# A change to a kernel

A Trainium2 kernel in raw Bass. Each change is traced through the code before it is run; then its result is given, and at the end why.

## The inputs

The reference program's inputs, by name, type and shape:

~~~text
L0_attn_hidden_states: float32 [2, 512, 256]
L0_attn_Wq: float32 [256, 2048]
L0_attn_Wk: float32 [256, 2048]
L0_attn_Wv: float32 [256, 2048]
L0_attn_Wo: float32 [2048, 256]
L0_attn_bo: float32 [256]
L0_ffn_router_w: float32 [256, 8]
L0_ffn_gate_w: float32 [8, 256, 256]
L0_ffn_up_w: float32 [8, 256, 256]
L0_ffn_down_w: float32 [8, 256, 256]
L0_ffn_shared_gate_w: float32 [256, 256]
L0_ffn_shared_up_w: float32 [256, 256]
L0_ffn_shared_down_w: float32 [256, 256]
L1_attn_Wqkv: float32 [256, 384]
L1_attn_bqkv: float32 [384]
L1_attn_Wo: float32 [256, 256]
L1_attn_bo: float32 [256]
L1_ffn_router_w: float32 [256, 8]
L1_ffn_gate_w: float32 [8, 256, 256]
L1_ffn_up_w: float32 [8, 256, 256]
L1_ffn_down_w: float32 [8, 256, 256]
L1_ffn_shared_gate_w: float32 [256, 256]
L1_ffn_shared_up_w: float32 [256, 256]
L1_ffn_shared_down_w: float32 [256, 256]
~~~

## The kernel

This version passes the check below. Parts that the changes do not touch are left out, as marked.

~~~python
from contextlib import ExitStack
import concourse.bass as bass
from concourse import mybir
F32 = mybir.dt.float32
F32R = mybir.dt.float32r
BF16 = mybir.dt.bfloat16
I32 = mybir.dt.int32
U32 = mybir.dt.uint32
ALU = mybir.AluOpType
ACT = mybir.ActivationFunctionType
AX = mybir.AxisListType
P = 128
B, S, D = 2, 512, 256
NT = B * S // P
TB = S // P
KC = D // P
EPS = 1e-5
# ... lines 18 to 20 left out
CH = SL // P
# ... lines 22 to 31 left out
NQ, NKV, HD = 32, 8, 8
# ... lines 33 to 38 left out
NG = B * NKV
SCALE = float(1.0 / HD ** 0.5)
def build(nc, a, out, phases=4):
    ctx = ExitStack()
    with ctx:
        def sem(name):
            return ctx.enter_context(nc.semaphore(name))
        arena_at = [0]
        names = {}
        def at(name, shape, dt, where):
            n = 1
            for d in shape[1:]:
                n *= d
            size = n * (2 if dt == BF16 else 4)
            t = nc.alloc_sbuf_tensor_at(name, shape, dt, offset=where[0])
            where[0] += (size + 31) // 32 * 32
            assert where[0] <= LIMIT, (name, where[0], LIMIT, here[0])
            return t
# ... lines 57 to 59 left out
        here = [(base + 31) // 32 * 32]
        x = at("x", [P, NT, D], F32, here)
        in_xn = [here[0]]
        xn = at("xn", [P, NT, D], F32, here)
        in_xT = [here[0]]
        xT = at("xT", [P, KC, B * S], F32, here)
        in_y, l1_in_y = [here[0]], [here[0]]
        y = at("y", [P, NT, D], F32, here)
        ident = at("ident", [P, P], F32, here)
        identb = at("identb", [P, P], BF16, here)
        ones = at("ones", [P, P], F32, here)
        onesb = at("onesb", [P, P], BF16, here)
        below = at("below", [P, P], BF16, here)
        same_head = at("same_head", [P, P], F32, here)
        pick_r = at("pick_r", [P, CH, P], F32R, here)
        up_to = at("up_to", [P, E, E], F32, here)
        rows_at = at("rows_at", [P, NT], F32, here)
        tile_no = at("tile_no", [P, 16], F32, here)
        rank_key = at("rank_key", [P, E], F32, here)
# ... lines 79 to 87 stand in the diff
        zeros = at("zeros", [P, D], F32, here)
        router = [at(f"router{l}", [P, KC, 32], F32, here) for l in range(2)]
        shared_gu = at("shared_gu", [P, KC, 2 * F], F32, here)
        shared_d = at("shared_d", [P, FC, D], F32, here)
        l0 = [here[0]]
        xT_hi = at("xT_hi", [P, KC, B * S], F32R, in_xT)
        xT_lo = at("xT_lo", [P, KC, B * S], F32R, in_y)
        xn_hi = at("xn_hi", [P, NT, D], F32R, l0)
        xn_lo = at("xn_lo", [P, NT, D], F32R, l0)
        wk_f, wq_f, wv_f = (at(n, [P, KC, SL], F32, l0) for n in ("wk_f", "wq_f", "wv_f"))
        wo_f = at("wo_f", [P, CH, D], F32, l0)
        wk_hi, wk_lo, wq_hi, wq_lo = (at(n, [P, KC, SL], F32R, l0) for n in ("wk_hi", "wk_lo", "wq_hi", "wq_lo"))
        k_hi = [at(f"k_hi{b}", [P, TB, SL], F32R, l0) for b in range(B)]
        k_lo = [at(f"k_lo{b}", [P, TB, SL], F32R, l0) for b in range(B)]
        kx = at("kx", [P, KC, SL], F32, l0)
# ... lines 103 to 108 left out
        kvo_hi = [at(f"kvo_hi{b}", [P, CH, D], F32R, l0) for b in range(B)]
        kvo_lo = [at(f"kvo_lo{b}", [P, CH, D], F32R, l0) for b in range(B)]
# ... lines 111 to 116 left out
        me = [here[0]]
        w_gu = at("w_gu", [P, E, KC, 2 * F], F32, me)
        in_wd = me[0]
        w_d = at("w_d", [P, E, FC, D], F32, me)
        y_shared = at("y_shared", [P, NT, D], F32, me)
        xg = [at(f"xg{i}", [P, D], F32, me) for i in range(4)]
        xgT = [at(f"xgT{i}", [P, KC, P], F32, me) for i in range(2)]
# ... lines 124 to 145 left out
        l1 = [here[0]]
        l1_first = [l1[0]]
        rest0 = [at(f"rest0_{i}", [P, TB, KEND], F32, l1) for i in range(2)]
        ks0 = at("ks0", [P, TB, NKV, 2, P], BF16, l1)
# ... lines 150 to 153 left out
        part = [[at(f"part{b}_{i}", [P, TB, KEND], BF16, l1) for i in range(3)] for b in range(B)]
        oT = at("oT", [P, S], F32, l1)
        kT = [at(f"kT{b}", [P, NKV, 2, S], BF16, l1) for b in range(B)]
        assert l1[0] >= me[0]
        qs = [at(f"qs{b}", [P, TB, NQ, HW], BF16, l1) for b in range(B)]
        ks1 = at("ks1", [P, TB, NKV, 2, P], BF16, l1)
        vals = at("vals", [P, NT, NKV, VW], F32, l1)
        bqkv = at("bqkv", [P, QKV], F32, l1)
        wqkv = at("wqkv", [P, KC, QKV], F32, l1)
        wo1 = at("wo1", [P, KC, D], F32, l1)
# ... lines 164 to 170 left out
        att = xn
        psum = ctx.enter_context(nc.psum_tensor("psum", [P, 8 * 512], F32))
        ps = [psum[:, i * 512:(i + 1) * 512] for i in range(8)]
        sorted_x = [nc.dram_tensor(f"sorted_x{l}", [NR * P, D], F32).ap() for l in range(2)]
        sorted_y = [nc.dram_tensor(f"sorted_y{l}", [NR * P, D], F32).ap() for l in range(2)]
        x_loaded = sem("x_loaded")
        small_loaded = sem("small_loaded")
# ... lines 178 to 184 stand in the diff
        last_summed = sem("last_summed")
        stored = sem("stored")
        w_loaded = {n: sem(f"w_loaded_{n}") for n in ("k", "q", "v", "o")}
        w_hi_ready, w_lo_ready = ({n: sem(f"w_{p}_{n}") for n in "kq"} for p in ("hi", "lo"))
        split_hi, split_lo, xT_lo_ready = sem("split_hi"), sem("split_lo"), sem("xT_lo_ready")
        product = sem("product")
        act_done, dve_done = sem("act_done"), sem("dve_done")
        ksum_ready = sem("ksum_ready")
        rec_ready = sem("rec_ready")
        q_hi_ready, q_lo_ready = sem("q_hi_ready"), sem("q_lo_ready")
        out_done = sem("out_done")
        y_ready = sem("y_ready")
        pool_chain = sem("pool_chain")
        act_chain = sem("act_chain")
        def trio(name):
            return [sem(f"{name}{l}") for l in range(2)]
# ... lines 201 to 206 left out
        xg_loaded = [[sem(f"xg_loaded{l}_{i}") for i in range(4)] for l in range(2)]
# ... lines 208 to 210 left out
        yr_stored = [[sem(f"yr_stored{l}_{i}") for i in range(4)] for l in range(2)]
        gathered = [[sem(f"gathered{l}_{half}") for half in range(2)] for l in range(2)]
        qkv_made, qkv_ready, turn_copied = (sem(n) for n in ("qkv_made", "qkv_ready", "turn_copied"))
        q_stacked, k_stacked = trio("q_stacked"), trio("k_stacked")
        ks0_consts, l1_consts, l1_loaded, part_ready = sem("ks0_consts"), sem("l1_consts"), sem("l1_loaded"), sem("part_ready")
        turned = sem("turned")
# ... lines 217 to 223 stand in the diff
            nc.tensor.matmul(o, lhs[0], rhs[1], start=False, stop=False, **kw)
            return nc.tensor.matmul(o, lhs[1], rhs[0], start=False, stop=stop, **kw)
        ORDER = [("K", b, t) for b in range(B) for t in range(TB)]
        ORDER += [("Q", 0, j) for j in range(CH)] + [("G", 0, c) for c in range(KC)] + [("S", 0, 0)]
        ORDER += [("KV", 0, 0)] + [("G", 1, c) for c in range(KC)] + [("N", 0, 0), ("S", 1, 0)]
# ... lines 229 to 242 left out
        def bank(n):
            return ps[ORDER.index(n) % BANKS]
        acc = [[ps[4 + 2 * b + i] for i in range(2)] for b in range(B)]
        NORMS = 8
        def load(eng, dst, src, s):
            return eng.dma_start(dst, src).then_inc(s, 16)
        def sync_program(sp):
            xv = a["L0_attn_hidden_states"].rearrange("b (t p) d -> p (b t) d", p=P)
            for half in range(2):
                load(sp, x[:, half * TB:(half + 1) * TB, :], xv[:, half * TB:(half + 1) * TB, :], x_loaded)
# ... lines 253 to 279 left out
            for t in range(NT):
                sp.wait_ge(x_summed, (phases - 1) * NT + t + 1)
# ... lines 282 to 302 left out
        def sp_moe(sp, l):
            pre = f"L{l}_ffn_"
            shared_loads(sp, l)
            sp.wait_ge(y_ready, (2 * l + 1) * NT)
# ... lines 307 to 324 left out
        def gpsimd_program(pool):
            g = nc.gpsimd
            count = [0]
            def link(ins):
                count[0] += 1
                ins.then_inc(pool_chain, 1)
                pool.wait_ge(pool_chain, count[0])
            g.memset(zeros[:], 0.0).then_inc(consts, 1)
            g.memset(ones[:], 1.0).then_inc(consts, 1)
            g.memset(mhalf[:], -0.5).then_inc(consts, 1)
# ... lines 335 to 342 stand in the diff
            link(g.memset(pick[:], 0.0))
            g.affine_select(out=pick[:], in_=pick[:], compare_op=ALU.not_equal, fill=1.0, base=0,
                            pattern=[[-32, CH], [-1, 2], [0, P // 2]], channel_multiplier=1).then_inc(consts, 1)
# ... lines 346 to 351 left out
            g.iota(rank_key[:], pattern=[[-1, E]], base=E, **kw).then_inc(consts, 1)
            g.memset(onesb[:], 1.0).then_inc(consts, 1)
            for l in range(2):
# ... lines 355 to 376 stand in the diff
            g.memset(ks[1][:].bitcast(F32), 0.0).then_inc(l1_consts, 1)
            for b in range(B):
                g.memset(qs[b][:, :, :, MAXAT:HW].bitcast(F32), 0.0).then_inc(l1_consts, 1)
# ... lines 380 to 384 left out
        def pool_l0(pool, link):
# ... lines 386 to 394 left out
            for half in range(2):
                sl = slice(half * TB, (half + 1) * TB)
                pool.wait_ge(split_hi, half + 1)
                g.tensor_tensor(xn_lo[:, sl], xn[:, sl], xn_hi[:, sl].bitcast(F32), ALU.subtract).then_inc(split_lo, 1)
            weight_lo("q", 0)
            for s in range(NS):
                for b in range(B):
# ... lines 402 to 405 left out
                    link(g.tensor_tensor(ksum_t[:], hi[:, 0:2], hi[:, 2:4], ALU.add))
                    link(g.tensor_tensor(rest_of(lo)[0], lo[:, 0], lo[:, 1], ALU.add))
                    link(g.tensor_tensor(ksum_t[:, 1], ksum_t[:, 0], ksum_t[:, 1], ALU.add))
                    link(g.tensor_tensor(ksum_t[:, 0], lo[:, 2], lo[:, 3], ALU.add))
                    link(g.tensor_tensor(ksum_t[:, 0], ksum_t[:, 0], ksum[:], ALU.add))
                    g.tensor_tensor(ksum[:], ksum_t[:, 0], ksum_t[:, 1], ALU.add).then_inc(ksum_ready, 1)
# ... lines 412 to 414 left out
        def rest_of(_):
            return [ksum[:]]
        def pool_moe(pool, l):
# ... lines 418 to 420 left out
            for t in range(NT):
                pool.wait_ge(scaled[l], t + 1)
                g.indirect_dma_start(sorted_x[l][:, :], bass.IndirectOffsetOnAxis(ap=slot[:, t:t + 1], axis=0),
                                     xn[:, t, :], None).then_inc(scattered[l], 16)
            if l == 0 and phases > 2:
# ... lines 426 to 432 left out
        def vector_program(dve):
            v = nc.vector
            count = [0]
            def link(ins):
                count[0] += 1
                ins.then_inc(dve_chain, 1)
                dve.wait_ge(dve_chain, count[0])
            def mark(ins):
                count[0] += 1
                ins.then_inc(dve_chain, 1)
            def settle():
                dve.wait_ge(dve_chain, count[0])
            dve.wait_ge(consts, 4)
            v.tensor_copy(identb[:], ident[:]).then_inc(const_casts, 1)
            for i in range(2):
# ... lines 448 to 453 stand in the diff
                settle()
                for t in tiles:
# ... lines 456 to 482 stand in the diff
                v.tensor_tensor(xT_lo[:, :, cols], ps[i][:].rearrange("p (c n) -> p c n", c=KC),
                                xT_hi[:, :, cols].bitcast(F32), ALU.subtract).then_inc(xT_lo_ready, 1)
            for half in range(2):
                dve.wait_ge(x_loaded, 32)
                stats(x, half)
            for half in range(2):
                dve.wait_ge(xn_ready, (half + 1) * TB)
                sl = slice(half * TB, (half + 1) * TB)
                v.tensor_copy(xn_hi[:, sl], xn[:, sl]).then_inc(split_hi, 1)
# ... lines 492 to 501 left out
            def l0_y(b):
                dve.wait_ge(out_done, b + 1)
                for t in range(b * TB, (b + 1) * TB):
                    v.tensor_tensor(y[:, t, :], acc[b][t % TB // 2][:, t % 2 * D:(t % 2 + 1) * D], bo0[:],
# ... lines 506 to 512 stand in the diff
            def q_low(b, j):
                dve.wait_ge(q_hi_ready, (s * B + b) * CH + j + 1)
                v.tensor_tensor(q_lo[b][:, j], q[b][:, j], q_hi[b][:, j].bitcast(F32), ALU.subtract).then_inc(q_lo_ready, 1)
            for n in ORDER:
# ... lines 517 to 524 left out
                if kind == "K":
                    if s:
                        dve.wait_ge(ksum_ready, (s - 1) * B + b + 1)
                    ins = v.scalar_tensor_tensor(k_lo[b][:, i], pt[:], 0.0, k_hi[b][:, i].bitcast(F32),
                                                 ALU.max, ALU.subtract)
                elif kind == "S":
                    ins = v.tensor_tensor(nk[b][:, :, 0:2], pt[:].rearrange("p (j m) -> p j m", j=CH)[:, :, 0:2],
                                          same_head[:, 0:P:HC].unsqueeze(1).to_broadcast([P, CH, 2]), ALU.mult)
                elif kind == "KV":
                    ins = v.tensor_tensor(kv[b][:], pt[:].rearrange("p (j m) -> p j m", j=CH),
                                          same_head[:].unsqueeze(1).to_broadcast([P, CH, P]), ALU.mult)
# ... lines 536 to 543 left out
                elif kind == "KVO":
                    ins = v.tensor_tensor(kvo_lo[b][:, 2 * i:2 * i + 2], pt[:].rearrange("p (j m) -> p j m", j=2),
                                          kvo_hi[b][:, 2 * i:2 * i + 2].bitcast(F32), ALU.subtract)
                else:
                    ins = v.tensor_tensor(q[b][:, i], q[b][:, i], pt[:], ALU.mult)
                ins.then_inc(dve_done, 1)
# ... lines 550 to 554 left out
        def dve_moe(dve, link, l):
            v = nc.vector
            dve.wait_ge(logits_made[l], 1)
            v.tensor_copy(lgT[:], ps[6][:, 0:2 * P]).then_inc(lgT_ready[l], 1)
# ... lines 559 to 587 left out
            for t in range(NT):
                v.tensor_scalar(xn[:, t, :], xn[:, t, :], score[:, t:t + 1], None, ALU.mult).then_inc(scaled[l], 1)
            link(v.tensor_tensor(past[:], tile_no[:].unsqueeze(2).to_broadcast([P, 16, E]),
                                 tiles_end[:].unsqueeze(1).to_broadcast([P, 16, E]), ALU.is_ge))
            link(v.tensor_reduce(expert_f[:], past[:], AX.X, ALU.add))
            link(v.tensor_scalar(expert_f[:], expert_f[:], float(E - 1), None, ALU.min))
            v.tensor_copy(expert[:], expert_f[:]).then_inc(expert_ready[l], 1)
            for i in range(NU + 2):
                if i < NU:
# ... lines 597 to 599 left out
                    v.tensor_tensor(h[i % 2][:], sg[i % 2][:], ps[2 + i % 2][:, F:2 * F], ALU.mult).then_inc(h_ready[l], 1)
                if i >= 2:
# ... lines 602 to 604 left out
                    if r is not None and r >= 4:
                        dve.wait_ge(yr_stored[l][r % 4], 16 * (r // 4))
                    dst = y_shared[:, shared_tile(u), :] if r is None else yr[r % 4][:]
                    v.tensor_copy(dst, ps[6 + u % 2][:, 0:D]).then_inc(yr_ready[l], 1)
            dve.wait_ge(yr_ready[l], NU)
            def moe_y(half):
                dve.wait_ge(gathered[l][half], 16 * TB)
                for t in range(half * TB, (half + 1) * TB):
                    v.tensor_tensor(y[:, t, :], y[:, t, :], y_shared[:, t, :], ALU.add).then_inc(y_ready, 1)
            return moe_y
        def scalar_program(act):
            def turn(p, i):
                act.wait_ge(xT_made, 4 * p + i + 1)
                cols = slice(i * 256, (i + 1) * 256)
                dst = xT_hi if p == 0 else xT
                nc.scalar.activation(dst[:, :, cols], ps[i][:].rearrange("p (c n) -> p c n", c=KC),
                                     ACT.Copy).then_inc(xT_ready, 1)
            def weight_hi(n, s):
                full, hi = {"k": (wk_f, wk_hi), "q": (wq_f, wq_hi)}[n]
                if s:
                    act.wait_ge(product, made(s - 1, (n.upper(), 1, TB - 1)))
                    act.wait_ge(w_lo_ready[n], s)
                act.wait_ge(w_loaded[n], 16 * (s + 1))
# ... lines 628 to 637 stand in the diff
            def complete(p):
# ... lines 639 to 645 stand in the diff
            weight_hi("k", 0)
            weight_hi("q", 0)
            for i in range(4):
                turn(0, i)
            for s in range(NS):
                for n in ORDER:
                    kind, b, i = n
                    pt = bank(n)
                    if n in BY_ACT:
# ... lines 655 to 659 left out
                        elif kind == "G":
                            nc.scalar.activation(kx[:, i], pt[:], ACT.Copy).then_inc(act_done, 1)
# ... lines 662 to 665 left out
                        else:
                            nc.scalar.activation(kvo_hi[b][:, 2 * i:2 * i + 2],
                                                 pt[:].rearrange("p (j m) -> p j m", j=2), ACT.Copy).then_inc(act_done, 1)
                    elif kind == "BC":
                        act.wait_ge(dve_done, dve_through(s, n))
                        nc.scalar.activation(q_hi[b][:, i], q[b][:, i], ACT.Copy).then_inc(q_hi_ready, 1)
# ... lines 672 to 675 left out
            for p in range(1, phases):
# ... lines 677 to 682 left out
                if p == 1 and phases > 2:
                    act.wait_ge(gu_made[0], NU)
                    nc.scalar.activation(ks0[:].bitcast(F32).rearrange("p t g v n -> p (t g v n)").rearrange(
                        "p (r d) -> p r d", d=D), zeros[:].unsqueeze(1).to_broadcast([P, TB * NKV * P // D, D]),
                        ACT.Copy).then_inc(ks0_consts, 1)
                    act.wait_ge(ks0_consts, 1)
                    for ver in range(2):
                        at_ = ver * HW + MAXAT
                        nc.scalar.activation(ks0[:, :, :, ver, at_:at_ + 3], ones[:, 0:TB * NKV * 3].rearrange(
                            "p (t g i) -> p t g i", t=TB, g=NKV), ACT.Copy).then_inc(ks0_consts, 1)
            complete(phases - 1)
        def act_moe(act, l):
            act.wait_ge(best_ready[l], 1)
            nc.scalar.activation(score[:], best[:], ACT.Sigmoid).then_inc(score_ready[l], 1)
            for i in range(-2, NU + 1):
                if 0 <= i < NU:
# ... lines 699 to 701 left out
                    nc.scalar.activation(sg[i % 2][:], ps[2 + i % 2][:, 0:F], ACT.Silu).then_inc(silu_ready[l], 1)
                if 1 <= i:
# ... lines 704 to 707 left out
                    nc.scalar.activation(hT[u % 2][:], ps[4 + u % 2][:, 0:F].rearrange("p (c n) -> p c n", c=FC),
                                         ACT.Copy).then_inc(hT_ready[l], 1)
                r = i + 2 - NSF
                if 0 <= r < NR:
# ... lines 712 to 714 left out
                    nc.scalar.activation(xgT[r % 2][:], ps[r % 2][:, 0:D].rearrange("p (c n) -> p c n", c=KC),
                                         ACT.Copy).then_inc(xgT_ready[l], 1)
        def tensor_program(pe):
            mm = nc.tensor.matmul
            def turn_x(p):
                if p == 0:
                    pe.wait_ge(consts, 4)
                for i in range(4):
                    for t in (2 * i, 2 * i + 1):
                        pe.wait_ge(xn_ready, NT * p + t + 1)
# ... lines 725 to 738 left out
        def pe_slice(pe, s):
            mm = nc.tensor.matmul
# ... lines 741 to 746 left out
            for pos, n in enumerate(ORDER):
# ... lines 748 to 783 left out
                elif kind == "KV":
                    pe.wait_ge(w_loaded["v"], 16 * (s + 1))
                    pe.wait_ge(act_done, act_through(s, ("G", b, KC - 1)))
# ... lines 787 to 820 left out
        def pe_moe(pe, l):
            mm = nc.tensor.matmul
            if l == 0:
                pe.wait_ge(small_loaded, SMALL)
            pe.wait_ge(y_ready, (2 * l + 1) * NT)
# ... lines 826 to 864 left out
            def turn_h(u):
# ... lines 866 to 868 left out
                for c in range(FC):
                    last = nc.tensor.transpose(ps[4 + u % 2][:, c * P:(c + 1) * P], h[u % 2][:, c * P:(c + 1) * P], ident[:])
                last.then_inc(hT_made[l], 1)
            def turn_rows(r):
# ... lines 873 to 875 left out
                for c in range(KC):
                    last = nc.tensor.transpose(ps[r % 2][:, c * P:(c + 1) * P], xg[r % 4][:, c * P:(c + 1) * P], ident[:])
                last.then_inc(xgT_made[l], 1)
            def down(u):
# ... lines 880 to 887 left out
                for c in range(FC):
                    w = shared_d[:, c] if r is None else w_d[:, bass.ds(experts[r], 1), c, :]
                    last = mm(ps[6 + u % 2][:, 0:D], hT[u % 2][:, c], w, start=(c == 0), stop=(c == FC - 1))
                last.then_inc(d_made[l], 1)
            experts = {}
            for i in range(NU + 2):
# ... lines 894 to 904 left out
                            experts[k] = pe.value_load(expert[0:1, k:k + 1], min_val=0, max_val=E - 1)
                    turn_rows(r)
                if i >= 2:
# ... lines 908 to 913 stand in the diff
            items = []
            if c < TB:
                items.append(("k", 0, TB + c))
            if c in K1_AT:
                items.append(("k", 1, K1_AT.index(c)))
            if c % TB == 0 and c // TB + 1 < NG:
                items.append(("q1", 0, c // TB + 1))
            if c % TB == 1 and 0 <= (c - 5) // TB < NG:
                items.append(("q2", 0, (c - 5) // TB))
            if c % TB == 2 and 0 <= (c - 14) // TB < NG:
                items.append(("o", 0, (c - 14) // TB))
            return items
        END = STEPS + 12
# ... lines 927 to 931 left out
        def turn_bank(n):
            return ps[(7, 5, 6, 7, 5)[n] if n < len(FIRST) else 7]
        LAST_IN_BANK = {3: 0, 4: 1, 5: 3}
        def wait_read(eng, what):
            if what[0] == "o":
                eng.wait_ge(att_ready, BY_READER["dve"].index(what) + 1)
            else:
                eng.wait_ge(turn_copied, BY_READER["act"].index(what) + 1)
        def act_l1(act):
            def copy_turn(what):
# ... lines 942 to 944 left out
                if kind == "k":
                    half, t = i // TB, i % TB
                    dst, src = kT[b][:, half * 4:half * 4 + 4, :, t * P:(t + 1) * P], turned_.rearrange(
                        "p (g w n) -> p g w n", g=4, w=2)
                else:
                    dst, src = (qT1 if kind == "q1" else qT2)[i % 2][:], turned_.rearrange("p (i n) -> p i n", i=2)
                nc.scalar.activation(dst, src, ACT.Copy).then_inc(turn_copied, 1)
# ... lines 952 to 960 left out
            for c in range(END):
# ... lines 962 to 964 left out
                if 0 <= d < STEPS:
                    if d >= 3:
                        act.wait_ge(av_done, d - 2)
                for j in range(GH):
                    if j == 2:
                        for what in turns_at(c):
                            if what[0] != "o":
                                copy_turn(what)
# ... lines 973 to 982 stand in the diff
            at_, n = QUERY_AT[i]
            nh = heads.stop - heads.start
            dst = qs[b][:, t, heads, at_ * HD:(at_ + n) * HD].rearrange("p h (n d) -> p h n d", d=HD)
            src = part[b][i][:, t, heads.start * HD:heads.stop * HD].rearrange(
                "p (h d) -> p h d", d=HD).unsqueeze(2).to_broadcast([P, nh, n, HD])
            if eng is nc.scalar:
                return eng.activation(dst, src, ACT.Copy)
            return eng.tensor_copy(dst, src)
# ... lines 991 to 994 left out
        def pool_l1_loop(pool, link):
            g = nc.gpsimd
            b = 1
            def split(k, tiles, cols):
                i = k // 2
                src = qkv[:, b * TB + tiles.start:b * TB + tiles.stop, cols] if i == 0 else rest[b][i - 1][:, tiles, cols]
                if k % 2 == 0:
                    link(g.tensor_copy(part[b][i][:, tiles, cols], src))
                else:
                    link(g.tensor_tensor(rest[b][i][:, tiles, cols], src, part[b][i][:, tiles, cols], ALU.subtract))
            work = [lambda k=k: split(k, slice(0, TB), slice(NQ * HD, KEND)) for k in range(5)]
            work += [lambda ver=ver, at_=at_, i=i: stack_keys(g, b, ver, at_, i).then_inc(k_stacked[b], 1)
                     for ver in range(2) for at_, i in enumerate(KEY_PARTS)]
            work += [lambda k=k, t=t: split(k, slice(t, t + 1), slice(0, NQ * HD)) for t in range(TB) for k in range(5)]
# ... lines 1009 to 1013 left out
            for n in range(NG):
# ... lines 1015 to 1017 left out
                bb, gg = n // NKV, n % NKV
                pool.wait_ge(max_read, (n + 1) * TB * 2)
# ... lines 1020 to 1026 left out
        def pe_l1(pe):
            mm = nc.tensor.matmul
# ... lines 1029 to 1037 left out
            def turn(what):
# ... lines 1039 to 1041 left out
                into = turn_bank(n)
# ... lines 1043 to 1047 left out
                elif kind == "k":
                    pe.wait_ge(k_stacked[b], 2 * len(KEY_PARTS))
                    half, t = i // TB, i % TB
# ... lines 1051 to 1053 left out
                else:
                    b, g = i // NKV, i % NKV
                    pe.wait_ge(q_stacked[b], 3 * TB * (2 if b == 0 and g >= NKV // 2 else 1))
                    if kind == "q2":
                        pe.wait_ge(max_ready, i + 1)
                    for k in range(2):
                        for t in range(TB):
                            last = nc.tensor.transpose(
                                into.bitcast(BF16)[:, (k * TB + t) * P:(k * TB + t + 1) * P],
                                qs[b][:, t, GH * g + 2 * k:GH * g + 2 * k + 2, :].rearrange("p h w -> p (h w)"), identb[:])
                last.then_inc(turned, 1)
            def scores1(c, i):
                n, t = c // TB, c % TB
                b, g = n // NKV, n % NKV
                if 2 * c + i >= 2:
                    pe.wait_ge(max_read, 2 * c + i - 1)
                if t == 0 and i == 0:
                    wait_read(pe, ("q1", 0, n))
                    if g in (0, NKV // 2):
                        wait_read(pe, ("k", b, TB - 1 if g == 0 else 2 * TB - 1))
                for ver in range(2):
                    last = mm(ps[2 * i + ver], qT1[n % 2][:, i, t * P:(t + 1) * P], kT[b][:, g, ver, :],
                              start=True, stop=True)
                last.then_inc(s1_made, 1)
            def scores2(d, i):
                n, kc = d // TB, d % TB
                b, g = n // NKV, n % NKV
                if kc == 0 and i == 0:
                    wait_read(pe, ("q2", 0, n))
                for ver in range(2):
# ... lines 1084 to 1086 left out
                    mm(ps[4 + ver], kT[b][:, g, ver, kc * P:(kc + 1) * P], qT2[n % 2][:, i, :], start=True,
                       stop=True).then_inc(s2_made, 1)
            def weigh(d):
                n, kc = d // TB, d % TB
                b, g = n // NKV, n % NKV
                pe.wait_ge(exp_ready, (d + 1) * GH)
                if kc == 0 and n:
                    pe.wait_ge(oT_ready, n)
                for j in range(GH):
# ... lines 1096 to 1101 stand in the diff
            for c in range(END):
                d = c - LAG
                if c < STEPS:
                    scores1(c, 0)
                if 0 <= d < STEPS:
# ... lines 1107 to 1109 left out
                if 0 <= d - 1 < STEPS and (d - 1) % TB:
                    weigh(d - 1)
                if c < STEPS:
                    scores1(c, 1)
                if 0 <= d < STEPS:
# ... lines 1115 to 1138 stand in the diff
                dve.wait_ge(qkv_made, t + 1)
                v.tensor_tensor(qkv[:, t, :], ps[QKV_BANK[t]][:, 0:QKV], bqkv[:], ALU.add).then_inc(qkv_ready, 1)
            for t in range(TB):
                take(t)
            dve.wait_ge(qkv_ready, TB)
            keys = slice(NQ * HD, KEND)
            src = qkv[:, 0:TB, keys]
            for i in range(3):
                link(v.tensor_copy(part[0][i][:, :, keys], src))
                if i < 2:
                    link(v.tensor_tensor(rest[0][i][:, :, keys], src, part[0][i][:, :, keys], ALU.subtract))
                    src = rest[0][i][:, :, keys]
# ... lines 1151 to 1155 left out
            def query_step(hh, k):
                i, cols = k // 2, slice(HALVES[hh].start * HD, HALVES[hh].stop * HD)
                src = qkv[:, 0:TB, cols] if i == 0 else rest[0][i - 1][:, :, cols]
                if k % 2 == 0:
                    v.tensor_copy(part[0][i][:, :, cols], src).then_inc(part_ready, 1)
                    dve.wait_ge(part_ready, 3 * hh + i + 1)
                else:
                    link(v.tensor_tensor(rest[0][i][:, :, cols], src, part[0][i][:, :, cols], ALU.subtract))
# ... lines 1164 to 1168 left out
            mark(v.tensor_copy(vals[:, :, :, 0:HD], qkv[:, :, KEND:QKV].rearrange("p t (g d) -> p t g d", d=HD)))
            settle()
            def maximum(c, i):
# ... lines 1172 to 1175 left out
                v.tensor_reduce(mx[n % 2][:, t, 2 * i:2 * i + 2], psum[:, i * 1024:(i + 1) * 1024].rearrange(
                    "p (h n) -> p h n", h=2), AX.X, ALU.max, negate=True).then_inc(max_read, 1)
            def outputs(n):
                b, g = n // NKV, n % NKV
                dve.wait_ge(turned, turn_no(("o", 0, n)))
                o = ps[7].rearrange("p (t h w) -> p t h w", t=TB, h=GH)
                link(v.reciprocal(dn[:], o[:, :, :, HD]))
                for t in range(TB):
                    ins = v.tensor_tensor(
                        xn[:, b * TB + t, g * GH * HD:(g + 1) * GH * HD].rearrange("p (h d) -> p h d", d=HD),
                        o[:, t, :, 0:HD], dn[:, t, :].unsqueeze(2).to_broadcast([P, GH, HD]), ALU.mult)
                    if t < TB - 1:
# ... lines 1188 to 1193 stand in the diff
                    dve.wait_ge(av_done, (n + 1) * TB)
                    v.tensor_copy(oT[:], ps[6]).then_inc(oT_ready, 1)
                if c < STEPS:
                    maximum(c, 0)
                if c < STEPS:
                    maximum(c, 1)
                if c % TB == 2 and 0 <= (c - 14) // TB < NG:
# ... lines 1201 to 1210 stand in the diff
            sync_program(eng)
        @block.gpsimd
        def _(eng):
            gpsimd_program(eng)
        @block.vector
        def _(eng):
            vector_program(eng)
        @block.scalar
        def _(eng):
            scalar_program(eng)
        @block.tensor
        def _(eng):
# ... lines 1223 to 1228 left out
def kernel(**inputs):
# ... lines 1230 to 1238 left out
    out = nc.dram_tensor("out_x", (B, S, D), F32, kind="ExternalOutput").ap()
# ... lines 1240 to 1242 left out
~~~

## The check

Each version is built for the chip and then run in the instruction-level simulator with its race detector on. The run must end, and the outputs must be finite and agree with the reference within bounds. A version can fail by a data race, a semaphore race, a deadlock, NaN or inf, wrong values, a read of memory that it has not written, or a refusal by the build. The simulator fills memory that was never written with NaN and refuses most reads of bytes that still belong to an earlier tile.

## Change 1, to the kernel above

~~~diff
--- before.py
+++ after.py
@@ -79,9 +79,9 @@
         mhalf = at("mhalf", [P, NT], F32, here)
         stat = at("stat", [P, NT, 6], F32, here)
         mv = at("mv", [P, NT, 2], F32, here)
-        var = at("var", [P, NT], F32, here)
+        var = [at(f"var{i}", [P, NT], F32, here) for i in range(2)]
         nmean = [at(f"nmean{i}", [P, NT], F32, here) for i in range(2)]
-        rstd = at("rstd", [P, NT], F32, here)
+        rstd = [at(f"rstd{i}", [P, NT], F32, here) for i in range(2)]
         shift = [at(f"shift{i}", [P, NT], F32, here) for i in range(2)]
         bo0 = at("bo0", [P, D], F32, here)
         bo1 = at("bo1", [P, D], F32, here)
@@ -178,7 +178,7 @@
         consts = sem("consts")
         const_casts = sem("const_casts")
         zeroed = sem("zeroed")
-        var_ready, rstd_ready = sem("var_ready"), sem("rstd_ready")
+        var_ready, rstd_ready = ([sem(f"{n}_{of}") for of in "xy"] for n in ("var_ready", "rstd_ready"))
         dve_chain = sem("dve_chain")
         xn_ready, xT_made, xT_ready = sem("xn_ready"), sem("xT_made"), sem("xT_ready")
         x_summed = sem("x_summed")
@@ -217,7 +217,8 @@
         s1_made, max_read, max_ready = sem("s1_made"), sem("max_read"), sem("max_ready")
         s2_made, exp_ready = sem("s2_made"), sem("exp_ready")
         av_done, oT_ready, o_made, att_ready = sem("av_done"), sem("oT_ready"), sem("o_made"), sem("att_ready")
-        attT_made, attT_ready, proj_made = sem("attT_made"), sem("attT_ready"), sem("proj_made")
+        attT_made, proj_made = sem("attT_made"), sem("proj_made")
+        att0_copied, att1_copied = sem("att0_copied"), sem("att1_copied")
         block = ctx.enter_context(nc.Block())
         def split_mm(o, lhs, rhs, start, stop, **kw):
             nc.tensor.matmul(o, lhs[0], rhs[0], start=start, stop=False, **kw)
@@ -335,8 +336,8 @@
             link(g.memset(ident[:], 0.0))
             g.affine_select(out=ident[:], in_=ident[:], compare_op=ALU.not_equal, fill=1.0, base=0,
                             pattern=[[-1, P]], channel_multiplier=1).then_inc(consts, 1)
-            for n in range(2):
-                pool_rstd(pool, n)
+            for half in range(2):
+                pool_rstd(pool, 0, 0, half)
             link(g.memset(below[:], 1.0))
             g.affine_select(out=below[:], in_=below[:], compare_op=ALU.is_gt, fill=0.0, base=0,
                             pattern=[[1, P]], channel_multiplier=-1).then_inc(consts, 1)
@@ -355,22 +356,24 @@
                 g.memset(router[l][:], 0.0).then_inc(consts, 1)
             pool_l0(pool, link)
             for p in range(1, phases):
-                for n in range(4 * p - 2, 4 * p + 2):
-                    pool_rstd(pool, n)
+                norms = [(1, p - 1, 0), (1, p - 1, 1), (0, p, 0), (0, p, 1)]
+                for of, block_, half in norms if p != 3 else [norms[i] for i in (0, 2, 1, 3)]:
+                    pool_rstd(pool, of, block_, half)
                 if p == 2:
                     pool_l1_loop(pool, link)
                 if p != 2:
                     pool_moe(pool, p // 2)
-            for n in range(4 * phases - 2, 4 * phases):
-                pool_rstd(pool, n)
-        def pool_rstd(pool, n):
-            half = slice((n % 2) * TB, (n % 2 + 1) * TB)
+            for half in range(2):
+                pool_rstd(pool, 1, phases - 1, half)
+        def pool_rstd(pool, of, p, half):
+            sl = slice(half * TB, (half + 1) * TB)
+            n = 2 * p + half
             pool.wait_ge(consts, 3)
-            pool.wait_ge(var_ready, 2 * (n + 1))
-            nc.gpsimd.tensor_tensor(rstd[:, half], var[:, half], mhalf[:, half], ALU.pow).then_inc(rstd_ready, 1)
-            pool.wait_ge(rstd_ready, 2 * n + 1)
-            nc.gpsimd.tensor_tensor(shift[n // 2 % 2][:, half], nmean[n // 2 % 2][:, half], rstd[:, half],
-                                    ALU.mult).then_inc(rstd_ready, 1)
+            pool.wait_ge(var_ready[of], 2 * (n + 1))
+            nc.gpsimd.tensor_tensor(rstd[of][:, sl], var[of][:, sl], mhalf[:, sl], ALU.pow).then_inc(rstd_ready[of], 1)
+            pool.wait_ge(rstd_ready[of], 2 * n + 1)
+            nc.gpsimd.tensor_tensor(shift[of][:, sl], nmean[of][:, sl], rstd[of][:, sl],
+                                    ALU.mult).then_inc(rstd_ready[of], 1)
         def pool_l1(pool):
             g = nc.gpsimd
             g.memset(vals[:], 0.0).then_inc(l1_consts, 1)
@@ -448,6 +451,7 @@
                 for j in range(2):
                     v.memset(same_head[i * HC:(i + 1) * HC, j * HC:(j + 1) * HC], float(i == j)).then_inc(const_casts, 1)
             def stats(src, half):
+                of = int(src is y)
                 tiles = range(half * TB, (half + 1) * TB)
                 for t in tiles:
                     mark(v.bn_stats(stat[:, t, :], src[:, t, :]))
@@ -456,27 +460,35 @@
                     mark(v.bn_aggr(mv[:, t, :], stat[:, t, :]))
                 settle()
                 sl = slice(half * TB, (half + 1) * TB)
-                v.tensor_scalar(var[:, sl], mv[:, sl, 1], EPS, None, ALU.add).then_inc(var_ready, 1)
-                v.tensor_scalar(nmean[src is y][:, sl], mv[:, sl, 0], -1.0, None, ALU.mult).then_inc(var_ready, 1)
+                v.tensor_scalar(var[of][:, sl], mv[:, sl, 1], EPS, None, ALU.add).then_inc(var_ready[of], 1)
+                v.tensor_scalar(nmean[of][:, sl], mv[:, sl, 0], -1.0, None, ALU.mult).then_inc(var_ready[of], 1)
+            def close_y(p, half, make_y):
+                make_y(half)
+                dve.wait_ge(y_ready, p * NT + (half + 1) * TB)
+                stats(y, half)
+            def close_x(p, half):
+                dve.wait_ge(rstd_ready[1], 2 * (2 * p + half) + 1)
+                if p:
+                    dve.wait_ge(x_summed, (p - 1) * NT + (half + 1) * TB)
+                for t in range(half * TB, (half + 1) * TB):
+                    ins = v.scalar_tensor_tensor(x[:, t, :], y[:, t, :], rstd[1][:, t:t + 1], x[:, t, :],
+                                                 ALU.mult, ALU.add)
+                    if p == phases - 1:
+                        ins.then_inc(last_summed, 1)
+                    else:
+                        mark(ins)
+                if p < phases - 1:
+                    settle()
+                    stats(x, half)
             def residual(p, make_y):
-                for half in range(2):
-                    make_y(half)
-                    dve.wait_ge(y_ready, p * NT + (half + 1) * TB)
-                    stats(y, half)
-                for half in range(2):
-                    dve.wait_ge(rstd_ready, 2 * (4 * p + 2 + half) + 1)
-                    if p:
-                        dve.wait_ge(x_summed, (p - 1) * NT + (half + 1) * TB)
-                    for t in range(half * TB, (half + 1) * TB):
-                        ins = v.scalar_tensor_tensor(x[:, t, :], y[:, t, :], rstd[:, t:t + 1], x[:, t, :],
-                                                     ALU.mult, ALU.add)
-                        if p == phases - 1:
-                            ins.then_inc(last_summed, 1)
-                        else:
-                            mark(ins)
-                    if p < phases - 1:
-                        settle()
-                        stats(x, half)
+                if p == 2:
+                    close_y(p, 1, make_y)
+                    close_x(p, 1)
+                else:
+                    for half in range(2):
+                        close_y(p, half, make_y)
+                    for half in range(2):
+                        close_x(p, half)
             def turn_lo(i):
                 dve.wait_ge(xT_ready, i + 1)
                 cols = slice(i * 256, (i + 1) * 256)
@@ -506,7 +518,7 @@
                                     ALU.add).then_inc(y_ready, 1)
             residual(0, l0_y)
             for p in range(1, phases):
-                make_y = dve_l1(dve, link, mark, settle) if p == 2 else dve_moe(dve, link, p // 2)
+                make_y = dve_l1(dve, link, mark, settle, close_y, close_x) if p == 2 else dve_moe(dve, link, p // 2)
                 residual(p, make_y)
         def dve_slice(dve, link, s):
             v = nc.vector
@@ -628,10 +640,10 @@
                 nc.scalar.activation(hi[:], full[:], ACT.Copy).then_inc(w_hi_ready[n], 1)
             def normalise(p):
                 for half in range(2):
-                    act.wait_ge(rstd_ready, 2 * (4 * p + half + 1))
+                    act.wait_ge(rstd_ready[0], 2 * (2 * p + half + 1))
                     for t in range(half * TB, (half + 1) * TB):
                         nc.scalar.activation(xn[:, t, :], x[:, t, :], ACT.Identity, bias=shift[0][:, t:t + 1],
-                                             scale=rstd[:, t:t + 1]).then_inc(xn_ready, 1)
+                                             scale=rstd[0][:, t:t + 1]).then_inc(xn_ready, 1)
                     if p:
                         turn(p, 2 * half)
                         turn(p, 2 * half + 1)
@@ -639,7 +651,7 @@
                 for t in range(NT):
                     if p == phases - 1:
                         act.wait_ge(last_summed, t + 1)
-                        act.wait_ge(rstd_ready, 2 * (4 * p + 2 + t // TB + 1))
+                        act.wait_ge(rstd_ready[1], 2 * (2 * p + t // TB + 1))
                     nc.scalar.activation(x[:, t, :], x[:, t, :], ACT.Identity,
                                          bias=shift[1][:, t:t + 1]).then_inc(x_summed, 1)
             normalise(0)
@@ -908,6 +920,8 @@
                     down(i - 2)
         STEPS = NG * TB
         LAG = 7
+        PROJ_AT = STEPS + 1
+        PROJ_BANK = [ps[2 + t % 2] for t in range(TB)] + [ps[t] for t in range(TB)]
         QKV_BANK = (4, 5, 6, 0, 1, 2, 3, 4)
         K1_AT = (7, 11, 15, 19, 23, 27, 31, 35)
         def turns_at(c):
@@ -973,10 +987,10 @@
                     if 0 <= d < STEPS:
                         act.wait_ge(s2_made, d * GH + j + 1)
                         nc.scalar.activation(pr[d % 3][:, j], ps[4 + j % 2], ACT.Exp, scale=SCALE).then_inc(exp_ready, 1)
-            for t in range(NT):
+            for t in range(TB, NT):
                 act.wait_ge(attT_made, t + 1)
                 nc.scalar.activation(xT[:, :, t * P:(t + 1) * P],
-                                     ps[t % 4][:, 0:D].rearrange("p (c n) -> p c n", c=KC), ACT.Copy).then_inc(attT_ready, 1)
+                                     ps[t][:, 0:D].rearrange("p (c n) -> p c n", c=KC), ACT.Copy).then_inc(att1_copied, 1)
         HALVES = (slice(0, NQ // 2), slice(NQ // 2, NQ))
         QUERY_AT = ((0, 3), (3, 2), (5, 1))
         def stack_queries(eng, b, t, i, heads=slice(0, NQ)):
@@ -1096,6 +1110,31 @@
                     last = mm(ps[6][j * VW:(j + 1) * VW, :], vals[:, b * TB + kc, g, :], pr[d % 3][:, j],
                               start=(kc == 0), stop=(kc == TB - 1), skip_group_check=True)
                 last.then_inc(av_done, 1)
+            def turn_att(t):
+                if t < TB:
+                    pe.wait_ge(att_ready, NKV)
+                    pe.wait_ge(max_read, 2 * STEPS)
+                    if t >= 2:
+                        pe.wait_ge(att0_copied, t - 1)
+                    into = ps[t % 2]
+                else:
+                    pe.wait_ge(att_ready, NG)
+                    into = ps[t]
+                for c in range(KC):
+                    last = nc.tensor.transpose(into[:, c * P:(c + 1) * P], xn[:, t, c * P:(c + 1) * P], ident[:])
+                last.then_inc(attT_made, 1)
+            def project(t):
+                if t < TB:
+                    pe.wait_ge(att0_copied, t + 1)
+                    if t >= 2:
+                        pe.wait_ge(y_ready, 2 * NT + t - 1)
+                else:
+                    pe.wait_ge(att1_copied, t - TB + 1)
+                    pe.wait_ge(y_ready, 2 * NT + TB)
+                for c in range(KC):
+                    last = mm(PROJ_BANK[t][:, 0:D], xT[:, c, t * P:(t + 1) * P], wo1[:, c],
+                              start=(c == 0), stop=(c == KC - 1))
+                last.then_inc(proj_made, 1)
             for what in FIRST:
                 turn(what)
             pe.wait_ge(qkv_ready, NT)
@@ -1115,24 +1154,15 @@
                     scores2(d, 1)
                 if 0 <= d - 1 < STEPS and (d - 1) % TB == 0:
                     weigh(d - 1)
-            for t in range(NT + 1):
-                if t < NT:
-                    pe.wait_ge(att_ready, NG)
-                    if t >= 4:
-                        pe.wait_ge(attT_ready, t - 3)
-                    for c in range(KC):
-                        last = nc.tensor.transpose(ps[t % 4][:, c * P:(c + 1) * P], xn[:, t, c * P:(c + 1) * P], ident[:])
-                    last.then_inc(attT_made, 1)
-                if t:
-                    u = t - 1
-                    pe.wait_ge(attT_ready, u + 1)
-                    if u >= 4:
-                        pe.wait_ge(y_ready, 2 * NT + u - 3)
-                    for c in range(KC):
-                        last = mm(ps[4 + u % 4][:, 0:D], xT[:, c, u * P:(u + 1) * P], wo1[:, c],
-                                  start=(c == 0), stop=(c == KC - 1))
-                    last.then_inc(proj_made, 1)
-        def dve_l1(dve, link, mark, settle):
+                if 0 <= c - PROJ_AT < TB:
+                    turn_att(c - PROJ_AT)
+                if 1 <= c - PROJ_AT <= TB:
+                    project(c - PROJ_AT - 1)
+            for t in range(TB, NT):
+                turn_att(t)
+            for t in range(TB, NT):
+                project(t)
+        def dve_l1(dve, link, mark, settle, close_y, close_x):
             v = nc.vector
             dve.wait_ge(l1_loaded, 48)
             def take(t):
@@ -1188,6 +1218,17 @@
                         mark(ins)
                     else:
                         ins.then_inc(att_ready, 1)
+            def l1_y(half):
+                for t in range(half * TB, (half + 1) * TB):
+                    dve.wait_ge(proj_made, t + 1)
+                    v.tensor_tensor(y[:, t, :], PROJ_BANK[t][:, 0:D], bo1[:], ALU.add).then_inc(y_ready, 1)
+            def copy_att(t):
+                dve.wait_ge(attT_made, t + 1)
+                v.tensor_copy(xT[:, :, t * P:(t + 1) * P],
+                              ps[t % 2][:, 0:D].rearrange("p (c n) -> p c n", c=KC)).then_inc(att0_copied, 1)
+            def y0(t):
+                dve.wait_ge(proj_made, t + 1)
+                v.tensor_tensor(y[:, t, :], PROJ_BANK[t][:, 0:D], bo1[:], ALU.add).then_inc(y_ready, 1)
             for c in range(END):
                 if c % TB == 0 and c >= 12 and (c - 12) // TB < NG:
                     n = (c - 12) // TB
@@ -1201,10 +1242,14 @@
                     outputs((c - 14) // TB)
                 if c < 5:
                     query_step(1, c)
-            def l1_y(half):
-                for t in range(half * TB, (half + 1) * TB):
-                    dve.wait_ge(proj_made, t + 1)
-                    v.tensor_tensor(y[:, t, :], ps[4 + t % 4][:, 0:D], bo1[:], ALU.add).then_inc(y_ready, 1)
+                if 0 <= c - PROJ_AT < TB:
+                    copy_att(c - PROJ_AT)
+                if 1 <= c - PROJ_AT <= TB:
+                    y0(c - PROJ_AT - 1)
+                if c == PROJ_AT + TB:
+                    close_y(2, 0, lambda half: None)
+                if c == PROJ_AT + TB + 2:
+                    close_x(2, 0)
             return l1_y
         @block.sync
         def _(eng):
~~~

### Trace

1. Hunks in order.
- `var`, `rstd` become two tiles each ([P, NT] F32, 32 bytes more apiece).
- `var_ready`, `rstd_ready` become lists over x and y. `attT_ready` is replaced by `att0_copied` and `att1_copied`.
- Pool: `pool_rstd(of, p, half)` has new counts, and the p = 3 order becomes 0, 2, 1, 3.
- DVE: `stats` picks `of`. `residual` splits into `close_y` and `close_x`, and p = 2 only closes half 1 there.
- ACT: `normalise` and `complete` wait on the split semaphores.
- `PROJ_AT` = 65. `PROJ_BANK` = banks 2, 3, 2, 3, 0, 1, 2, 3.
- `act_l1` copies only tiles 4..7, from `ps[t]` (banks 4..7).
- PE: `turn_att`, `project`. Batch 0 runs inside the loop, batch 1 after it.
- DVE L1 loop: `copy_att`, `y0`, `close_y(2, 0)` at c = 69, `close_x(2, 0)` at c = 71. `l1_y` reads `PROJ_BANK`.

2. Norm counts. `pool_rstd` has n = 2p + half and waits `var_ready[of]` for 2(n+1). For x the sequence n = 0, 1, 2, ... meets 2, 4, 6, ...; for y likewise, ending at n = 7 and 16. `close_x(2,0)` waits `rstd_ready[1]` for 2·4+1 = 9, the first increment of n = 4. `complete(3)` waits 2·(6+0+1) = 14, then 16; 16 is the total. Counts agree.

3. Pool order at p = 3: (1,2,0), (0,3,0), (1,2,1), (0,3,1). DVE makes stats(y,0) at c = 69, stats(x,0) at c = 71, then y half 1 and x half 1. Same order, so no cycle here. `pool_l1_loop` comes first and its last printed wait is `max_read` 128, met by DVE at c = 63. The remaining lines of that loop are left out.

4. Is `nmean[1]` overwritten before Pool reads it? For half 0 at p = 2, Pool's last read gave count 6, and DVE passed 7 in `close_x(1,1)`. For half 1 Pool's read gave 8, and DVE passes 9 in `close_x(2,0)` before `close_y(2,1)`. Closed. `complete(2)` needs `shift[1]`. If it follows `normalise(3)`, that waits `rstd_ready[0]` 16, and (0,3,1) is behind (1,2,1) on Pool. Each core takes its share in order, so completion on all cores covers the earlier instruction. The call order is in lines left out.

5. Batch 0 inside the loop, first trip c = 65. PE `turn_att(0)` waits `att_ready` 8 (outputs(7), c = 42) and `max_read` 128 (c = 63), then writes bank 0. The last scores in banks 0..3 have all been read. DVE `copy_att(0)` waits `attT_made` 1 and writes `xT`. The PE reads of `xT` for QKV were seen through `qkv_made`.
c = 66: `project(0)` waits `att0_copied` 1 and writes bank 2; `y0(0)` reads it and raises `y_ready` to 17.
c = 68: `turn_att(3)` waits `att0_copied` 2 and bank 1 is free; `project(2)` waits 3 and `y_ready` 17, which frees bank 2.
c = 69: `project(3)` waits `att0_copied` 4 and `y_ready` 18.

6. Does the loop deadlock? At c = 68 PE runs `weigh(60)`, which waits `oT_ready` 15 from DVE at c = 68. That needs `av_done` 60 (`weigh(59)`, PE c = 67), and DVE c = 67 needs `attT_made` 3 and `proj_made` 2, both from PE c = 67. DVE c = 71 waits only for Pool and `x_summed` 12. `outputs(15)` at c = 74 gives `att_ready` 16. No printed cycle.

7. Batch 1 on PE. `turn_att(4..7)` waits `att_ready` 16 and writes banks 4..7. Banks 4 and 5 were last read by the Exp activations, and `weigh(63)` waited `exp_ready` 256. Banks 6 and 7 were read by DVE before `att_ready` 16. `project(4..7)` waits `att1_copied` 1..4 and `y_ready` 20. Banks 0 and 1 were freed by `att0_copied` 4, banks 2 and 3 by `y_ready` 20. Closed.

8. Who next writes banks 0..3, which now hold the projections of tiles 4..7? DVE reads them in `l1_y(1)`: `v.tensor_tensor(y[:, t, :], PROJ_BANK[t][:, 0:D], ...)`, so tile 4 is in bank 0. After `pe_l1` comes `turn_x(3)`, whose printed wait is `pe.wait_ge(xn_ready, NT * p + t + 1)`, 25 and 26 for i = 0. ACT's `turn` reads that result from `ps[i]`, so it is transposed into bank i, bank 0 first. Does `xn_ready` 26 imply that DVE has read tile 4?
`normalise(3)` half 0 waits `rstd_ready[0]` 2·(6+0+1) = 14. Pool gives that in (0,3,0), after `var_ready[0]` 14, which DVE raises in `stats(x, 0)` at c = 71. That stands before `close_y(2, 1, make_y)` in DVE's program. ACT has also only waited for `attT_made` 8, a PE increment. So the chain to `xn_ready` 26 holds no DVE read of tile 4.

9. Does another PE wait give the order? `project(4..7)` stops at `y_ready` 20, and tile 4's read raises it to 21. `pe_moe` has `pe.wait_ge(y_ready, (2 * l + 1) * NT)` = 24, but the router needs `xT`, so `turn_x(3)` must precede `pe_moe`; `turn_x` is local to `tensor_program` and cannot be called inside `pe_moe`. Lines 725 to 738 are left out and could hold a further wait; none is printed.
Before the change the projections lay in banks 4..7, and `xn_ready` for p = 3 followed stats(x), which followed all of `l1_y`. Both protections are gone for half 0.
So the transposes of tiles 0 and 1 into bank 0 (i = 0), and of tiles 2 and 3 into bank 1 (i = 1), are unordered against DVE's reads of tiles 4 and 5 there. The Trainium skill's PSUM page says that a TensorE write and a VectorE read on one bank and quadrant must be guarded by a semaphore, since the hardware does not arbitrate. For i = 2 and 3, `xn_ready` 29 onward needs half 1's norm, which follows `l1_y`, so banks 2 and 3 are ordered.

10. Other reuse. `y` is now written from c = 66, while an L1 tile may lie in its bytes (`l1_in_y`). Which tile uses it is left out, so nothing is concluded. `normalise(3)` half 0 overwrites `xn` tiles 0..3, but ACT has waited `attT_made` 8, so the PE transposes are finished. MoE loads by SP after `shared_loads` wait `y_ready` 24, still the last projection read.

11. Weighing. The counts, the norm order and the in-loop batch 0 work hold on the printed lines. The fault found is the missing order between `l1_y` reading banks 0 and 1 and `turn_x(3)` rewriting them. It is a missing edge even if DVE usually reads in time, so the race detector should report it, with only an unseen wait in `turn_x` able to save the version. A data race on PSUM is the forecast.

Verdict before the run: it fails with a data race (chance of passing: 14 in 100).

### Result

The version failed with a data race.

~~~text
PsumBankConflict: PSUM bank conflict (core 0): DVE READ(psum) and the earlier PE WRITE(psum) both use PSUM bank 0, partitions 0-31, and nothing orders them: the earlier instruction is PE instruction #2722 and engine DVE is only synchronized with PE instructions through #2712.
Prior Instruction I-8564 :  PE Matmult out=[dt.float32@psum_set+384:[[4096, 128], [1, 128]]] in=[dt.float32@ident_53_set:[[128, 128], [1, 128]], dt.float32@xn_50_set+384:[[2048, 128], [1, 128]]] start_tensor_calc=True stop_tensor_calc=True is_transpose=True tile_size=(128, 128) tile_position=(0, 0)  update:S[xT_made]++1
Current Instruction I-2326 : DVE TensorTensor wait:S[proj_made]>=5 out=[dt.float32@y_52_set+1024:[[2048, 128], [1, 256]]] in=[dt.float32@psum_set:[[4096, 128], [1, 256]], dt.float32@bo1_76_set:[[256, 128], [1, 256]]] op=AluOpType.add  update:S[y_ready]++1
~~~

## Trying a fix

Steps 8 and 9 found it: DVE's `proj_made` >= 5 read of tile 4 (`y` offset 1024, bank 0) races PE #2722, a `turn_x(3)` transpose raising `xT_made`. PE must await `y_ready` 21 for bank 0 and 22 for bank 1.

~~~diff
--- before.py
+++ after.py
@@ -733,4 +733,6 @@
                     pe.wait_ge(consts, 4)
                 for i in range(4):
+                    if p == 3 and i < 2:
+                        pe.wait_ge(y_ready, 2 * NT + TB + i + 1)
                     for t in (2 * i, 2 * i + 1):
                         pe.wait_ge(xn_ready, NT * p + t + 1)
~~~

The reads of tiles 4 and 5 raise `y_ready` to 21 and 22, so each rewrite of banks 0 and 1 now follows its read. DVE needs only `proj_made` 5 and 6, raised earlier in PE's program, so no cycle arises. The later increments follow in DVE order. Banks 2 and 3 remain ordered through `xn_ready`. The remaining risk is a second fault in phase 3, such as the left-out call order of `complete(2)`. Chance of passing: 85 in 100.

The patched version passed the check.

The run confirms that the patch removes the reported race and shows no other in the simulator; the patched version was not run on a chip. It cures the fault with one wait per bank. The bank 1 wait was not tested alone. The patch holds phase 3's transposes into bank 0 until DVE has read tile 4, and those into bank 1 until it has read tile 5. "DVE needs only `proj_made` 5 and 6" is false: DVE first passes `close_x(2, 0)`, which waits for `rstd_ready[1]` 9 and `x_summed` 12. Neither wait needs a transpose of phase 3, and the run ended, so the patch makes no cycle.

## Why change 1 failed

The rule is the message's and the Trainium skill's PSUM page: PE and DVE on one bank and quadrant need a semaphore between them. Before the change the projections of tiles 4..7 sat in banks 4..7, and both x halves' stats followed all of `l1_y`. After it, tile 4 is projected into bank 0 and half 0's stats come before `l1_y(1)`, so `xn_ready` 26 no longer implies that DVE has read tile 4. That page measured a raised error and wrong data when accesses overlap, so on a chip this version could end with that error or give wrong values; it was not run there.

The trace in hindsight. The trace's forecast was right. Steps 8 and 9 decided it, and the message confirms the pair on bank 0. Step 9 rested on left-out lines 725 to 738; the result settles that no wait there orders the pair. Its bank 1 claim is not named by the message, so likely. Step 10's doubt about `y` bytes is settled in the simulator, since the patched version keeps those writes.

To carry over. When a change moves PSUM results to other banks, or lets later work start before they are read, find the next writer of each such bank and check that the waits and program order before it place it after the last read there.
